# A change to a kernel

A Trainium2 kernel in raw Bass. Each change is traced through the code before it is run; then its result is given, and at the end why.

## The inputs

From the reference program:

~~~python
kernel_name = 'mk_seq_postln_d1_jaxref_r4_5cb9ad'
_drawn_inputs = setup_inputs
def setup_inputs(seed: int=0):
    np.random.seed(seed)
    _w = jnp.asarray
    def _L0_attn_setup():
        import jax, jax.numpy as jnp
        import numpy as np
        B, S, E, H = (2, 512, 256, 16)
        D = E // H
        key = jax.random.key(seed)
        ks = jax.random.split(key, 8)
        hidden_states = jax.random.normal(ks[0], (B, S, E), dtype=jnp.float32)
        Wq = jax.random.normal(ks[1], (E, E), dtype=jnp.float32) * 0.02
        Wk = jax.random.normal(ks[2], (E, E), dtype=jnp.float32) * 0.02
        Wv = jax.random.normal(ks[3], (E, E), dtype=jnp.float32) * 0.02
        bq = jnp.zeros((E,), jnp.float32)
        bk = jnp.zeros((E,), jnp.float32)
        bv = jnp.zeros((E,), jnp.float32)
        eye = jnp.eye(E, dtype=jnp.float32)
        Wfq = eye + jax.random.normal(ks[4], (E, E), dtype=jnp.float32) * 0.02
        Wfk = eye + jax.random.normal(ks[5], (E, E), dtype=jnp.float32) * 0.02
        bfq = jnp.zeros((E,), jnp.float32)
        bfk = jnp.zeros((E,), jnp.float32)
        return dict(hidden_states=hidden_states, Wq=Wq, bq=bq, Wk=Wk, bk=bk, Wv=Wv, bv=bv, Wfq=Wfq, bfq=bfq, Wfk=Wfk, bfk=bfk)
    _L0_attn_in = _L0_attn_setup()
    def _L0_ffn_setup():
        import jax, jax.numpy as jnp
        import numpy as np
        B, S, D, T = (4, 1024, 256, 8)
        key = jax.random.key(seed)
        k1, k2, k3, k4 = jax.random.split(key, 4)
        x = jax.random.normal(k1, (B, S, D), dtype=jnp.float32)
        tile_sigs = jax.random.normal(k2, (T, D), dtype=jnp.float32)
        bound = 1.0 / np.sqrt(D)
        W = jax.random.uniform(k3, (T, D, D), minval=-bound, maxval=bound, dtype=jnp.float32)
        b = jax.random.uniform(k4, (T, D), minval=-bound, maxval=bound, dtype=jnp.float32)
        return {'x': x, 'tile_sigs': tile_sigs, 'W': W, 'b': b}
    _L0_ffn_in = _L0_ffn_setup()
    _d = {'L0_attn_hidden_states': _L0_attn_in['hidden_states'], 'L0_attn_Wq': _L0_attn_in['Wq'], 'L0_attn_bq': _L0_attn_in['bq'], 'L0_attn_Wk': _L0_attn_in['Wk'], 'L0_attn_bk': _L0_attn_in['bk'], 'L0_attn_Wv': _L0_attn_in['Wv'], 'L0_attn_bv': _L0_attn_in['bv'], 'L0_attn_Wfq': _L0_attn_in['Wfq'], 'L0_attn_bfq': _L0_attn_in['bfq'], 'L0_attn_Wfk': _L0_attn_in['Wfk'], 'L0_attn_bfk': _L0_attn_in['bfk'], 'L0_ffn_tile_sigs': _L0_ffn_in['tile_sigs'], 'L0_ffn_W': _L0_ffn_in['W'], 'L0_ffn_b': _L0_ffn_in['b']}
    _x0 = _d['L0_attn_hidden_states']
    _d['L0_attn_hidden_states'] = jax.random.normal(jax.random.fold_in(jax.random.key(seed), 1), (4, 1024, 256), dtype=_x0.dtype)
    del _x0
    return _d
def setup_inputs(seed=0):
    import zlib
    import numpy as np
    out = dict(_drawn_inputs(seed))
    spreads = {'L0_attn_bq': (0.0, 0.8),
     'L0_attn_bk': (0.0, 0.723),
     'L0_attn_bv': (0.0, 0.1),
     'L0_attn_bfq': (0.0, 0.414),
     'L0_attn_bfk': (0.0, 0.8)}
    factors = {'L0_attn_Wq': 3.13, 'L0_attn_Wfq': 3.15}
    for name, (base, spread) in spreads.items():
        noise = np.random.default_rng([zlib.crc32(name.encode()), seed]).standard_normal(out[name].shape)
        drawn = base * np.exp(spread * noise) if base else spread * noise
        out[name] = jnp.asarray(drawn.astype(out[name].dtype))
    for name, factor in factors.items():
        out[name] = (out[name] * factor).astype(out[name].dtype)
    return out
~~~

## The kernel

This version passes the check below. Parts that the changes do not touch are left out, as marked.

~~~python
from contextlib import ExitStack
import concourse.bass as bass
from concourse import mybir
F32 = mybir.dt.float32
F32R = mybir.dt.float32r
F16 = mybir.dt.float16
I32 = mybir.dt.int32
ALU = mybir.AluOpType
ACT = mybir.ActivationFunctionType
AX = mybir.AxisListType.X
P = 128
HEADS = 16
EPS = 1e-5
BATCH = 8
CHUNK = 4
NT = 32
def front_slot(t):
    return 2 * t
def pair_slot(p):
    return 4 * p + 20
def ctx_slot(t):
    return pair_slot(t // 2) + (1 if t % 2 == 0 else 3)
def kv_slot(b):
    return front_slot(BATCH * b + BATCH - 1) + 5
def g_slot(t):
    b = t // BATCH
    return max(front_slot(t) + 3, kv_slot(b - 1) + 2 if b else 0)
GROUP_SIZES = [8, 4, 4, 4, 4, 4, 4]
GROUP_FIRST = [sum(GROUP_SIZES[:g]) for g in range(len(GROUP_SIZES))]
GROUP_MOST = max(GROUP_SIZES)
def group_slot(g):
    return pair_slot((GROUP_FIRST[g] + GROUP_SIZES[g]) // 2 - 1)
CUTS = [16, 24, 28, 32]
ROW_TILES = [8, 8, 4, 19]
PHASE_FIRST = [sum(ROW_TILES[:k]) for k in range(len(CUTS))]
WORD = 8
WORD_FIRST = [sum(-(-c // WORD) for c in ROW_TILES[:k]) for k in range(len(CUTS) + 1)]
EXPERT_TILES = 39
GROUP = 4
CUT_GROUP = [max(g for g in range(len(GROUP_SIZES)) if GROUP_FIRST[g] < c) for c in CUTS]
EARLY_SLOT = 72
PACED = 12
SLOTS = 150
def c_slot(n):
    return EARLY_SLOT + 2 * n if n < PACED else EARLY_SLOT + 2 * PACED + n - PACED
def group_of(n):
    return range(n - n % GROUP, min(n - n % GROUP + GROUP, EXPERT_TILES))
def ends_group(n):
    return n == group_of(n)[-1]
def group_cols(n):
    return slice(group_of(n)[0], group_of(n)[-1] + 1)
NORM_SLOTS = []
# ... lines 53 to 55 left out
def norm_slot(n):
    return NORM_SLOTS[n]
def at(slot_of, count, lag=0):
    out = {}
    for i in range(count):
        out.setdefault(slot_of(i) + lag, []).append(i)
    return out
def build(nc, x, xT, Wq, Wk, WfqT, WfkT, WvT, bq, bk, bv, bfq, bfk, sigsT, W, b, out):
    N, E = x.shape
    X = W.shape[0]
    BATCHES = 4
# ... lines 67 to 70 left out
    HW = E // HEADS
    HH = HEADS // 2
    KVW = P + HH
    ROW = E + 8
    REGION = N + P
    FILL = X * REGION
    WORDS = WORD_FIRST[-1]
    MOST = 24
    PAIRS = NT // 2
    XT_RING, X_RING, E_RING, ET_RING, Y_RING, XS_RING = 4, 16, 4, 11, 8, 8
    rows = nc.dram_tensor("routed_rows", (FILL + P, ROW), F32, kind="Internal").ap()
    with ExitStack() as ctx:
        def sb(name, shape, dt=F32):
            return ctx.enter_context(nc.sbuf_tensor(name, shape, dt))
        def sem(name):
            return ctx.enter_context(nc.semaphore(name))
        def sems(name, n):
            return [sem(f"{name}{i}") for i in range(n)]
        x_sb = sb("x_sb", [P, X_RING, E])
        xT_sb = sb("xT_sb", [P, 2, 2, CHUNK * P])
        xTs = sb("xTs", [P, XT_RING, 2, 2, P], F32R)
        w_sb = sb("w_sb", [P, 2, X * E])
        bias_sb = sb("bias_sb", [P, X * E])
        wkq = sb("wkq", [P, 2, 2, 2, E], F32R)
        wvT_sb = sb("wvT_sb", [P, 2, E])
        bk_row = sb("bk_row", [P, E])
        bq_row = sb("bq_row", [P, E])
        bv_row = sb("bv_row", [P, E])
        w_raw = sb("w_raw", [P, 4, 2, E])
        b_col = sb("b_col", [P, 2, 2])
        b_wide = sb("b_wide", [P, 2, 2, P])
        bf_row = sb("bf_row", [P, 2, E])
        ident = sb("ident", [P, P])
        head_mask = sb("head_mask", [P, HH])
        before = sb("before", [P, P], F16)
        ones = sb("ones", [P, P], F16)
        one_col = sb("one_col", [P, 1])
        ones_x = sb("ones_x", [P, X])
        eps = sb("eps", [P, 1])
        sigs = sb("sigs", [P, 2, X])
        sign_neg = sb("sign_neg", [P, 2, X])
        sign = sb("sign", [P, 2, X])
        iota_i = sb("iota_i", [P, 2 * X], I32)
        iota_j = sb("iota_j", [P, MOST], I32)
        j_f = sb("j_f", [P, MOST])
        falling = sb("falling", [P, GROUP_MOST, X])
        place_value = sb("place_value", [P, WORD])
        filler = sb("filler", [P, ROW])
        neg_s = sb("neg_s", [P, 3, 2, E])
        neg_max = sb("neg_max", [P, 3, 2])
        ek = sb("ek", [P, 2, E])
        zsum = sb("zsum", [P, 2])
        rz = sb("rz", [P, 2])
        ekn = sb("ekn", [P, E_RING, E])
        esum = sb("esum", [P, 2, E])
        gT_sb = sb("gT_sb", [P, 2, E])
        ksum = sb("ksum", [P, 2])
        kv_tmp = sb("kv_tmp", [P, 2, P])
        kvd = sb("kvd", [P, 2, 2, KVW])
        eq = sb("eq", [P, E_RING, E])
        eT_sb = sb("eT_sb", [P, ET_RING, 2, P])
        rden = sb("rden", [P, 2, 2, 2, HH])
        ctxn = sb("ctxn", [P, 2, 2, E])
        y = sb("y", [P, Y_RING, E])
        stats = sb("stats", [P, NT, 6])
        mv = sb("mv", [P, NT, 2])
        lnv = sb("lnv", [P, NT])
        rstd = sb("rstd", [P, NT])
        nmr = sb("nmr", [P, NT])
        x1 = sb("x1", [P, NT, ROW])
        x1T = sb("x1T", [P, 2, 2, 2, P])
        best = sb("best", [P, GROUP_MOST])
        is_best = sb("is_best", [P, GROUP_MOST, X])
        first = sb("first", [P, GROUP_MOST])
        onehot = sb("onehot", [P, 2, 1 + GROUP_MOST, X], F16)
        at_row = sb("at_row", [P, GROUP_MOST, X])
        row_of = sb("row_of", [P, NT], I32)
        count_i = sb("count_i", [P, X], I32)
        tiles_i = sb("tiles_i", [P, X], I32)
        tiles_f = sb("tiles_f", [P, X])
        taken = sb("taken", [P, X])
        avail = sb("avail", [P, X])
        tile_end = sb("tile_end", [P, X])
        used = sb("used", [P, X])
        base = sb("base", [P, X + 1])
        skip = sb("skip", [P, X])
        past = sb("past", [P, MOST, X])
        skipped = sb("skipped", [P, MOST, X])
        off_f = sb("off_f", [P, MOST])
        exp_f = sb("exp_f", [P, MOST])
        packed = sb("packed", [P, MOST])
        packed_f = sb("packed_f", [P, MOST // WORD])
        row_tab = sb("row_tab", [P, EXPERT_TILES + WORD], I32)
        expert_tab = sb("expert_tab", [P, WORDS], I32)
        pad_tab = sb("pad_tab", [P, X], I32)
        xs = sb("xs", [P, XS_RING, ROW])
        xs_id = sb("xs_id", [P, EXPERT_TILES], I32)
        xsT = sb("xsT", [P, 4, 2, P])
        yc = sb("yc", [P, Y_RING, E])
        c_stats = sb("c_stats", [P, EXPERT_TILES, 6])
        c_mv = sb("c_mv", [P, EXPERT_TILES, 2])
        c_lnv = sb("c_lnv", [P, EXPERT_TILES])
        c_rstd = sb("c_rstd", [P, EXPERT_TILES])
        c_nmr = sb("c_nmr", [P, EXPERT_TILES])
        o_sb = sb("o_sb", [P, Y_RING, E])
        assert X ** WORD <= 1 << 24
        low = [ctx.enter_context(nc.psum_tensor(f"bank{i}", [P, 512], F32)) for i in range(3)]
        pair_banks = ctx.enter_context(nc.psum_tensor("pair_banks", [P, 2, 512], F32))
        high = [ctx.enter_context(nc.psum_tensor(f"bank{i}", [P, 512], F32)) for i in range(5, 8)]
        bank = low + [pair_banks[:, i, :] for i in range(2)] + high
        fold_ps, fold_row_ps = bank[2][:, :], bank[6][:, 0:E]
        proj_ps = [bank[i][:, :].rearrange("p (k e) -> p k e", k=2) for i in range(2)]
        eT_ps = bank[2][:, 0:E].rearrange("p (c t) -> p c t", c=2)
        ctx_pair = pair_banks[:, :, 0:2 * KVW].rearrange("p t (h e) -> p t h e", h=2)
        x1T_ps = bank[5][:, :].rearrange("p (t c n) -> p t c n", t=2, c=2)
        score_ps = bank[6][:, 0:GROUP_MOST * X].rearrange("p (t e) -> p t e", t=GROUP_MOST)
        rank_ps = bank[6][:, GROUP_MOST * X:2 * GROUP_MOST * X].rearrange("p (t e) -> p t e", t=GROUP_MOST)
        count_ps = bank[6][:, 2 * GROUP_MOST * X:2 * GROUP_MOST * X + X]
        gT_ps = bank[7][:, :].rearrange("p (c e) -> p c e", c=2)
        kv_ps = bank[7][:, 0:E].rearrange("p (h e) -> p h e", h=2)
        ksum_ps = bank[7][:, E:E + 2]
        def f_bank(n):
            return n % 2 if n < PHASE_FIRST[-1] else (0, 1, 3)[n % 3]
        def xsT_bank(n):
            return (2, 7)[n % 2] if n < PHASE_FIRST[-1] else (2, 7, 4)[n % 3]
        def last_in_bank(bank_of, n):
            same = [m for m in range(n) if bank_of(m) == bank_of(n)]
            return same[-1] if same else None
        def f_ps(n):
            return bank[f_bank(n)][:, 0:E]
        def xsT_ps(n):
            return bank[xsT_bank(n)][:, 0:E].rearrange("p (c t) -> p c t", c=2)
        wk_loaded, wq_loaded, wv_loaded = sem("wk_loaded"), sem("wq_loaded"), sem("wv_loaded")
        sigs_loaded, wx_loaded, fill_stored = sem("sigs_loaded"), sem("wx_loaded"), sem("fill_stored")
        ones_ready, consts, consts_v = sem("ones_ready"), sem("consts"), sem("consts_v")
        sign_step, sign_ready, prep, w_ready = sem("sign_step"), sem("sign_ready"), sem("prep"), sem("w_ready")
        b_widened, fold_ready, fold_high, fold_saved = sem("b_widened"), sem("fold_ready"), sem("fold_high"), sem("fold_saved")
        xT_loaded, x_loaded = sems("xT_loaded", 2), sems("x_loaded", X_RING // CHUNK)
        xTs_high, xTs_ready = sem("xTs_high"), sem("xTs_ready")
        proj_ready, neg_ready, exp_ready = sem("proj_ready"), sem("neg_ready"), sem("exp_ready")
        rz_ready, ekn_ready, g_done, esum_ready = sem("rz_ready"), sem("ekn_ready"), sem("g_done"), sem("esum_ready")
        gT_saved, kv_ready, ksum_ready = sem("gT_saved"), sem("kv_ready"), sem("ksum_ready")
        kv_biased, kvd_ready = sem("kv_biased"), sem("kvd_ready")
        eT_ready, eT_saved, ctx_ready = sem("eT_ready"), sem("eT_saved"), sem("ctx_ready")
        rden_ready, ctxn_ready, y_ready = sem("rden_ready"), sem("ctxn_ready"), sem("y_ready")
        stats_ready, mv_ready, lnv_ready = sem("stats_ready"), sem("mv_ready"), sem("lnv_ready")
        rstd_ready, nmr_ready, x1_ready = sem("rstd_ready"), sem("nmr_ready"), sem("x1_ready")
        x1T_ready, x1T_saved, scored = sem("x1T_ready"), sem("x1T_saved"), sem("scored")
        best_ready, is_best_ready, ranked_best = sem("best_ready"), sem("is_best_ready"), sem("ranked_best")
        first_ready, onehot_ready, rank_ready = sem("first_ready"), sem("onehot_ready"), sem("rank_ready")
        at_row_ready, row_ready, carry_ready = sem("at_row_ready"), sem("row_ready"), sem("carry_ready")
        rows_stored = sems("rows_stored", len(CUTS))
        count_ready, count_read, table_step = sem("count_ready"), sem("count_read"), sem("table_step")
        row_tab_ready, expert_tab_ready = sem("row_tab_ready"), sem("expert_tab_ready")
        pads_ready, pads_stored = sem("pads_ready"), sem("pads_stored")
        xs_loaded, xs_id_saved = sems("xs_loaded", XS_RING), sem("xs_id_saved")
        xsT_ready, xsT_saved = sem("xsT_ready"), sem("xsT_saved")
        f_ready, f_biased, f_stats, f_mv = sem("f_ready"), sem("f_biased"), sem("f_stats"), sem("f_mv")
        f_lnv, f_rstd, f_nmr, f_normed = sem("f_lnv"), sem("f_rstd"), sem("f_nmr"), sem("f_normed")
        out_stored = sems("out_stored", Y_RING)
        CONSTS = 11 + WORD
        def halves(ap):
            return ap.rearrange("(c p) w -> p c w", c=2)
        def in_all(ap):
            return ap.rearrange("(o w) -> o w", o=1).to_broadcast([P, ap.shape[0]])
        def pair_of(p):
            return slice(2 * p, 2 * p + 2)
        def ring_pair(p, ring):
            return slice(2 * p % ring, 2 * p % ring + 2)
        def esums(t):
            return t // BATCH * (BATCH - 1) + max(t % BATCH, 1)
        def phase_of(cut_list, t):
            return min(k for k, cut in enumerate(cut_list) if t < cut)
        def expert_phase(n):
            return max(k for k, first_n in enumerate(PHASE_FIRST) if first_n <= n)
        def starts_word(n):
            return (n - PHASE_FIRST[expert_phase(n)]) % WORD == 0
        def load_experts(engine, n):
            k = expert_phase(n)
            engine.wait_ge(expert_tab_ready, k + 1)
            w = WORD_FIRST[k] + (n - PHASE_FIRST[k]) // WORD
            return engine.value_load(expert_tab[0:1, w:w + 1], min_val=0, max_val=X ** WORD - 1)
        def expert_columns(word, n):
            bits, i = X.bit_length() - 1, (n - PHASE_FIRST[expert_phase(n)]) % WORD
            return bass.ds(((word >> (bits * i)) & (X - 1)) * E, E)
        def projected(t):
            return t + 2 if t else 1
        splits = at(front_slot, NT, -3)
        fronts, ctxs = at(front_slot, NT), at(ctx_slot, NT)
        pairs = at(pair_slot, PAIRS)
        groups = at(group_slot, len(GROUP_SIZES))
        gs, kvs = at(g_slot, NT), at(kv_slot, BATCHES)
        tiles_c, norms_c = at(c_slot, EXPERT_TILES), at(norm_slot, EXPERT_TILES)
        cut_at = {group_slot(g): k for k, g in enumerate(CUT_GROUP)}
        def scatter_slot(t):
            g = max(g for g in range(len(GROUP_SIZES)) if GROUP_FIRST[g] <= t)
            return group_slot(g) + 15 + t - GROUP_FIRST[g]
        scatters = at(scatter_slot, NT)
        block = ctx.enter_context(nc.Block())
        @block.sync
        def _(sp):
            def load_xT(c):
                if c >= 2:
                    sp.wait_ge(xTs_ready, CHUNK * (c - 1))
                sp.dma_start(xT_sb[:, c % 2, :, :], halves(xT[:, c * CHUNK * P:(c + 1) * CHUNK * P])
                             ).then_inc(xT_loaded[c % 2], 16)
            def load_x(c):
                ring = X_RING // CHUNK
                if c >= ring:
                    sp.wait_ge(y_ready, CHUNK // 2 * (c - ring + 1))
                sp.dma_start(x_sb[:, c % ring * CHUNK:c % ring * CHUNK + CHUNK, :],
                             x[c * CHUNK * P:(c + 1) * CHUNK * P, :].rearrange("(t p) e -> p t e", p=P)
                             ).then_inc(x_loaded[c % ring], 16)
            sp.dma_start(w_raw[:, 0], halves(Wk)).then_inc(wk_loaded, 16)
            sp.dma_start(w_raw[:, 1], halves(WfkT)).then_inc(wk_loaded, 16)
            load_xT(0)
            sp.dma_start(w_raw[:, 2], halves(Wq)).then_inc(wq_loaded, 16)
            sp.dma_start(w_raw[:, 3], halves(WfqT)).then_inc(wq_loaded, 16)
            load_x(0)
            load_xT(1)
            load_x(1)
            sp.dma_start(sigs[:, :, :], halves(sigsT)).then_inc(sigs_loaded, 16)
            sp.dma_start(wvT_sb[:, :, :], halves(WvT)).then_inc(wv_loaded, 16)
            sp.dma_start(bv_row[:, :], in_all(bv)).then_inc(wv_loaded, 16)
            for c in range(2, NT // CHUNK):
                load_xT(c)
                load_x(c)
                if c == 3:
                    for h in range(2):
                        sp.dma_start(w_sb[:, h, :].rearrange("p (x e) -> p x e", x=X),
                                     W[:, h * P:(h + 1) * P, :].rearrange("x p e -> p x e")).then_inc(wx_loaded, 16)
                if c == 4:
                    sp.dma_start(bias_sb[:, :], in_all(b.rearrange("x e -> (x e)"))).then_inc(wx_loaded, 16)
            def first_rows(n, count):
                return nc.values_load_multi_w_load_instructions(
                    row_tab[0:1, n:n + count], engines=[mybir.EngineType.SP], min_val=0, max_val=FILL)[1]
            for k, (first_n, count) in enumerate(zip(PHASE_FIRST, ROW_TILES)):
                last = k == len(CUTS) - 1
                if last:
                    sp.wait_ge(pads_ready, 1)
                    for e in range(X):
                        end = sp.value_load(pad_tab[0:1, e:e + 1], min_val=0, max_val=FILL)
                        sp.dma_start(rows[bass.ds(end, P), :], filler[:, :]).then_inc(pads_stored, 16)
                sp.wait_ge(row_tab_ready, k + 1)
                for n in range(first_n, first_n + count):
                    if n % GROUP == 0:
                        start = first_rows(n, GROUP)
                    if n == first_n:
                        sp.wait_ge(rows_stored[k], 16 * (CUTS[k] - (CUTS[k - 1] if k else 0)))
                        if last:
                            sp.wait_ge(pads_stored, 16 * X)
                            sp.wait_ge(fill_stored, 16)
                    if n >= XS_RING and n % GROUP == 0:
                        sp.wait_ge(xs_id_saved, n // GROUP - XS_RING // GROUP + 1)
                    sp.dma_start(xs[:, n % XS_RING, :], rows[bass.ds(start[n % GROUP], P), :]
                                 ).then_inc(xs_loaded[n % XS_RING], 16)
            for slot in range(Y_RING):
                sp.wait_ge(out_stored[slot], 16 * len(range(slot, EXPERT_TILES, Y_RING)))
        @block.gpsimd
        def _(pool):
            pool.memset(ones[:, :], 1.0).then_inc(ones_ready, 1)
            pool.memset(ident[:, :], 0.0).then_inc(consts, 1)
            pool.memset(head_mask[:, :], 1.0).then_inc(consts, 1)
            pool.memset(before[:, :], 1.0).then_inc(consts, 1)
            pool.memset(eps[:, :], EPS).then_inc(consts, 1)
            pool.memset(one_col[:, :], 1.0).then_inc(consts, 1)
            pool.memset(ones_x[:, :], 1.0).then_inc(consts, 1)
            pool.memset(base[:, X:X + 1], float(FILL // P)).then_inc(consts, 1)
            for i in range(WORD):
                pool.memset(place_value[:, i:i + 1], float(X ** i)).then_inc(consts, 1)
            pool.iota(iota_j[:, :], pattern=[[1, MOST]], base=0, channel_multiplier=0).then_inc(consts, 1)
            pool.iota(iota_i[:, 0:X], pattern=[[-1, X]], base=X, channel_multiplier=0).then_inc(consts, 1)
            pool.iota(iota_i[:, X:2 * X], pattern=[[REGION // P, X]], base=0, channel_multiplier=0).then_inc(consts, 1)
            pool.memset(filler[:, :], 0.0).then_inc(consts, 1)
            pool.wait_ge(consts, CONSTS)
            pool.affine_select(out=ident[:, :], in_=ident[:, :], compare_op=ALU.not_equal, fill=1.0, base=0,
                               pattern=[[-1, P]], channel_multiplier=1).then_inc(consts_v, 1)
            pool.affine_select(out=before[:, :], in_=before[:, :], compare_op=ALU.is_ge, fill=0.0, base=-1,
                               pattern=[[1, P]], channel_multiplier=-1).then_inc(consts_v, 1)
            pool.affine_select(out=head_mask[:, :], in_=head_mask[:, :], compare_op=ALU.is_ge, fill=0.0, base=0,
                               pattern=[[-HW, HH]], channel_multiplier=1).then_inc(consts_v, 1)
            pool.iota(filler[:, E:E + 1].bitcast(I32), pattern=[[0, 1]], base=N,
                      channel_multiplier=0).then_inc(consts_v, 1)
            pool.memset(x1[:, :, E:ROW], 0.0).then_inc(consts_v, 1)
            pool.wait_ge(consts_v, 5)
            pool.affine_select(out=head_mask[:, :], in_=head_mask[:, :], compare_op=ALU.is_ge, fill=0.0,
                               base=HW - 1, pattern=[[HW, HH]], channel_multiplier=-1).then_inc(consts_v, 1)
            pool.iota(x1[:, :, E].bitcast(I32), pattern=[[P, NT]], base=0, channel_multiplier=1).then_inc(consts_v, 1)
            pool.dma_start(rows[FILL:FILL + P, :], filler[:, :]).then_inc(fill_stored, 16)
            last_row, last_token = pool.to_reg(FILL + P - 1), pool.to_reg(N - 1)
            pool.wait_ge(consts_v, 7)
            def expert_weights(c):
                pool.wait_ge(wx_loaded, 48)
                v = w_sb[:, c, :].rearrange("p (x e) -> p x e", x=X)[:, :, c * P:(c + 1) * P]
                pool.tensor_tensor(v, v, ident[:, None, :].to_broadcast([P, X, P]), ALU.add).then_inc(w_ready, 1)
            def sum_keys(t):
                b, k = divmod(t, BATCH)
                if k == 0:
                    return
                if k == 1:
                    if b >= 2:
                        pool.wait_ge(kv_ready, b - 1)
                    first_in = ekn[:, (t - 1) % E_RING, :]
                else:
                    pool.wait_ge(esum_ready, esums(t) - 1)
                    first_in = esum[:, b % 2, :]
                pool.wait_ge(ekn_ready, t + 1)
                pool.tensor_tensor(esum[:, b % 2, :], first_in, ekn[:, t % E_RING, :], ALU.add).then_inc(esum_ready, 1)
            def scatter_x1(t):
                g = max(g for g in range(len(GROUP_SIZES)) if GROUP_FIRST[g] <= t)
                pool.wait_ge(row_ready, g + 1)
                pool.wait_ge(x1_ready, t + 1)
                pool.indirect_dma_start(
                    out=rows, out_offset=bass.IndirectOffsetOnAxis(ap=row_of[:, t:t + 1], axis=0),
                    in_=x1[:, t, :], in_offset=None, bounds_check=last_row,
                    oob_is_err=False).then_inc(rows_stored[phase_of(CUTS, t)], 16)
            def scatter_out(n):
                pool.wait_ge(xs_id_saved, n // GROUP + 1)
                pool.wait_ge(f_normed, n + 1)
                pool.indirect_dma_start(
                    out=out, out_offset=bass.IndirectOffsetOnAxis(ap=xs_id[:, n:n + 1], axis=0),
                    in_=o_sb[:, n % Y_RING, :], in_offset=None, bounds_check=last_token,
                    oob_is_err=False).then_inc(out_stored[n % Y_RING], 16)
            for S in range(SLOTS):
                for t in fronts.get(S - 3, ()):
                    sum_keys(t)
                if S in (36, 38):
                    expert_weights((S - 36) // 2)
                for t in scatters.get(S, ()):
                    scatter_x1(t)
                for n in norms_c.get(S, ()):
                    scatter_out(n)
        @block.scalar
        def _(act):
            act.dma_start(b_col[:, 0], bk).then_inc(wk_loaded, 16)
            act.dma_start(bf_row[:, 0], in_all(bfk)).then_inc(wk_loaded, 16)
            act.dma_start(b_col[:, 1], bq).then_inc(wq_loaded, 16)
            act.dma_start(bf_row[:, 1], in_all(bfq)).then_inc(wq_loaded, 16)
            act.preload_act_table_set("natural_log_exp_and_others")
            def save_eT(t):
                act.wait_ge(eT_ready, t + 1)
                if t >= ET_RING:
                    act.wait_ge(ctx_ready, t - ET_RING + 1)
                act.copy(eT_sb[:, t % ET_RING], eT_ps).then_inc(eT_saved, 1)
            def scale_keys(t):
                act.wait_ge(rz_ready, t + 1)
                if t >= E_RING:
                    act.wait_ge(g_done, t - E_RING + 1)
                    act.wait_ge(esum_ready, esums(t - E_RING))
                act.activation(ekn[:, t % E_RING, :], ek[:, t % 2, :], ACT.Copy,
                               scale=rz[:, t % 2:t % 2 + 1]).then_inc(ekn_ready, 1)
            def deviations(p):
                act.wait_ge(mv_ready, p + 1)
                act.activation(lnv[:, pair_of(p)], mv[:, pair_of(p), 1], ACT.Ln, bias=eps[:, 0:1]).then_inc(lnv_ready, 1)
                act.wait_ge(lnv_ready, p + 1)
                act.activation(rstd[:, pair_of(p)], lnv[:, pair_of(p)], ACT.Exp, scale=-0.5).then_inc(rstd_ready, 1)
            def save_x1T(p):
                act.wait_ge(x1T_ready, p + 1)
                if p >= 2:
                    act.wait_ge(scored, p - 1)
                act.copy(x1T[:, p % 2], x1T_ps).then_inc(x1T_saved, 1)
            def save_gT(b):
                act.wait_ge(g_done, BATCH * (b + 1))
                if b:
                    act.wait_ge(kv_ready, b)
                act.copy(gT_sb[:, :, :], gT_ps).then_inc(gT_saved, 1)
            def normalise(t):
                act.wait_ge(nmr_ready, t // 2 + 1)
                act.activation(x1[:, t, 0:E], y[:, t % Y_RING, :], ACT.Identity, scale=rstd[:, t:t + 1],
                               bias=nmr[:, t:t + 1]).then_inc(x1_ready, 1)
            def key_exponents(t):
                act.wait_ge(neg_ready, 2 * t + 1)
                act.activation(ek[:, t % 2, :], neg_s[:, t % 3, 0, :], ACT.Exp, scale=-1.0,
                               bias=neg_max[:, t % 3, 0:1], accum_out=zsum[:, t % 2:t % 2 + 1]).then_inc(exp_ready, 1)
            def query_exponents(t):
                act.wait_ge(neg_ready, 2 * t + 2)
                if t >= E_RING:
                    act.wait_ge(eT_ready, t - E_RING + 1)
                act.activation(eq[:, t % E_RING, :], neg_s[:, t % 3, 1, :], ACT.Exp, scale=-1.0,
                               bias=neg_max[:, t % 3, 1:2]).then_inc(exp_ready, 1)
            def save_xsT(n):
                act.wait_ge(xsT_ready, n + 1)
                if n >= 4:
                    act.wait_ge(f_ready, n - 3)
                act.copy(xsT[:, n % 4], xsT_ps(n)).then_inc(xsT_saved, 1)
                if ends_group(n):
                    first_n, last_n = group_of(n)[0], group_of(n)[-1]
                    act.copy(xs_id[:, group_cols(n)],
                             xs[:, first_n % XS_RING:last_n % XS_RING + 1, E].bitcast(I32)).then_inc(xs_id_saved, 1)
            def expert_deviations(n):
                cols = group_cols(n)
                act.wait_ge(f_mv, n // GROUP + 1)
                act.activation(c_lnv[:, cols], c_mv[:, cols, 1], ACT.Ln, bias=eps[:, 0:1]).then_inc(f_lnv, 1)
                act.wait_ge(f_lnv, n // GROUP + 1)
                act.activation(c_rstd[:, cols], c_lnv[:, cols], ACT.Exp, scale=-0.5).then_inc(f_rstd, 1)
            def normalise_expert(n):
                slot = n % Y_RING
                act.wait_ge(f_nmr, n // GROUP + 1)
                if n >= Y_RING:
                    act.wait_ge(out_stored[slot], 16 * (n // Y_RING))
                act.activation(o_sb[:, slot, :], yc[:, slot, :], ACT.Identity, scale=c_rstd[:, n:n + 1],
                               bias=c_nmr[:, n:n + 1]).then_inc(f_normed, 1)
            act.wait_ge(consts_v, 7)
            for S in range(SLOTS):
                for p in pairs.get(S - 7, ()):
                    deviations(p)
                for t in fronts.get(S - 1, ()):
                    scale_keys(t)
                for t in fronts.get(S - 3, ()):
                    save_eT(t)
                for p in pairs.get(S - 10, ()):
                    save_x1T(p)
                for b in kvs.get(S + 1, ()):
                    save_gT(b)
                for p in pairs.get(S - 8, ()):
                    normalise(2 * p)
                    normalise(2 * p + 1)
                for t in fronts.get(S, ()):
                    key_exponents(t)
                    query_exponents(t)
                for n in tiles_c.get(S - 1, ()):
                    save_xsT(n)
                for n in tiles_c.get(S - 5, ()):
                    if ends_group(n):
                        expert_deviations(n)
                for n in norms_c.get(S, ()):
                    normalise_expert(n)
        @block.vector
        def _(dve):
            def widen(i, loaded):
                dve.wait_ge(loaded, 64)
                dve.tensor_copy(b_wide[:, i], b_col[:, i, :, None].to_broadcast([P, 2, P])).then_inc(b_widened, 1)
            def save_fold(i, row):
                wc = wkq[:, :, :, i, :]
                fold = fold_ps.rearrange("p (c f) -> p c f", c=2)
                dve.wait_ge(fold_ready, 2 * i + 1)
                dve.tensor_copy(wc[:, 0], fold).then_inc(fold_high, 1)
                dve.wait_ge(fold_high, i + 1)
                dve.tensor_tensor(wc[:, 1], fold, wc[:, 0], ALU.subtract).then_inc(fold_saved, 1)
                dve.wait_ge(fold_ready, 2 * i + 2)
                dve.tensor_tensor(row[:, :], fold_row_ps, bf_row[:, i], ALU.add).then_inc(fold_saved, 1)
            def signs():
                dve.wait_ge(sigs_loaded, 16)
                dve.tensor_scalar(sign_neg[:, :, :], sigs[:, :, :], 0.0, None, ALU.is_lt).then_inc(sign_step, 1)
                dve.wait_ge(sign_step, 1)
                dve.scalar_tensor_tensor(out=sign[:, :, :].rearrange("p c x -> p (c x)"),
                                         in0=sigs[:, :, :].rearrange("p c x -> p (c x)"), scalar=0.0,
                                         in1=sign_neg[:, :, :].rearrange("p c x -> p (c x)"), op0=ALU.is_gt,
                                         op1=ALU.subtract).then_inc(sign_ready, 1)
            def tables_start():
                dve.tensor_copy(falling[:, :, :], iota_i[:, None, 0:X].to_broadcast([P, GROUP_MOST, X])).then_inc(prep, 1)
                dve.tensor_copy(onehot[:, 0, 0, :], iota_i[:, X:2 * X]).then_inc(prep, 1)
                dve.tensor_copy(taken[:, :], iota_i[:, X:2 * X]).then_inc(prep, 1)
                dve.tensor_copy(j_f[:, :], iota_j[:, :]).then_inc(prep, 1)
            def split(t):
                part = xT_sb[:, t // CHUNK % 2, :, t % CHUNK * P:(t % CHUNK + 1) * P]
                if t % CHUNK == 0:
                    dve.wait_ge(xT_loaded[t // CHUNK % 2], 16 * (t // CHUNK // 2 + 1))
                if t >= XT_RING:
                    dve.wait_ge(proj_ready, t - XT_RING + 2)
                dve.tensor_copy(xTs[:, t % XT_RING, 0], part).then_inc(xTs_high, 1)
                dve.wait_ge(xTs_high, t + 1)
                dve.tensor_tensor(xTs[:, t % XT_RING, 1], part, xTs[:, t % XT_RING, 0],
                                  ALU.subtract).then_inc(xTs_ready, 1)
            def maximum(t, i):
                dve.wait_ge(proj_ready, projected(t) + (1 if i and not t else 0))
                if t >= 3:
                    dve.wait_ge(exp_ready, 2 * (t - 3) + 2)
                dve.tensor_tensor_reduce(neg_s[:, t % 3, i, :], proj_ps[t % 2][:, i, :], (bk_row, bq_row)[i][:, :],
                                         -1.0, 3.0e38, ALU.add, ALU.min,
                                         neg_max[:, t % 3, i:i + 1]).then_inc(neg_ready, 1)
            def key_scale(t):
                dve.wait_ge(exp_ready, 2 * t + 1)
                if t >= 2:
                    dve.wait_ge(ekn_ready, t - 1)
                dve.reciprocal(rz[:, t % 2:t % 2 + 1], zsum[:, t % 2:t % 2 + 1]).then_inc(rz_ready, 1)
# ... lines 547 to 566 left out
            def denominators(p):
                dve.wait_ge(ctx_ready, 2 * p + 2)
                dve.reciprocal(rden[:, p % 2], ctx_pair[:, :, :, P:KVW]).then_inc(rden_ready, 1)
            def divide(p):
                dve.wait_ge(rden_ready, p + 1)
                dve.tensor_tensor(ctxn[:, p % 2].rearrange("p t (h w) -> p (t h) w", w=HW),
                                  ctx_pair[:, :, :, 0:P],
                                  rden[:, p % 2].rearrange("p t c h -> p (t c h)")[:, :, None]
                                  .to_broadcast([P, 2 * HEADS, HW]), ALU.mult).then_inc(ctxn_ready, 1)
            def add_tokens(p):
                dve.wait_ge(ctxn_ready, p + 1)
                if 2 * p >= Y_RING:
                    dve.wait_ge(x1_ready, 2 * p + 2 - Y_RING)
                dve.tensor_tensor(y[:, ring_pair(p, Y_RING), :], ctxn[:, p % 2], x_sb[:, ring_pair(p, X_RING), :],
                                  ALU.add).then_inc(y_ready, 1)
            def statistics(t):
                dve.wait_ge(y_ready, t // 2 + 1)
                dve.bn_stats(stats[:, t, :], y[:, t % Y_RING, :]).then_inc(stats_ready, 1)
            def moments(p):
                dve.wait_ge(stats_ready, 2 * p + 2)
                dve.bn_aggr(mv[:, 2 * p, :], stats[:, 2 * p, :])
                dve.bn_aggr(mv[:, 2 * p + 1, :], stats[:, 2 * p + 1, :]).then_inc(mv_ready, 1)
            def shifts(p):
                dve.wait_ge(rstd_ready, p + 1)
                dve.scalar_tensor_tensor(out=nmr[:, pair_of(p)], in0=mv[:, pair_of(p), 0], scalar=-1.0,
                                         in1=rstd[:, pair_of(p)], op0=ALU.mult, op1=ALU.mult).then_inc(nmr_ready, 1)
# ... lines 593 to 628 left out
            def step(instruction):
                table_steps[0] += 1
                instruction.then_inc(table_step, 1)
            def stepped():
                dve.wait_ge(table_step, table_steps[0])
# ... lines 634 to 703 left out
            def add_bias(n, word):
                dve.wait_ge(f_ready, n + 1)
                if n >= Y_RING:
                    dve.wait_ge(f_normed, n - Y_RING + 1)
                dve.tensor_tensor(yc[:, n % Y_RING, :], f_ps(n), bias_sb[:, expert_columns(word, n)],
                                  ALU.add).then_inc(f_biased, 1)
            def expert_shifts(n):
                cols = group_cols(n)
                dve.wait_ge(f_rstd, n // GROUP + 1)
                dve.scalar_tensor_tensor(out=c_nmr[:, cols], in0=c_mv[:, cols, 0], scalar=-1.0,
                                         in1=c_rstd[:, cols], op0=ALU.mult, op1=ALU.mult).then_inc(f_nmr, 1)
            def expert_statistics(n):
                dve.wait_ge(f_biased, n + 1)
                dve.bn_stats(c_stats[:, n, :], yc[:, n % Y_RING, :]).then_inc(f_stats, 1)
            def expert_moments(n):
                for i in group_of(n):
                    dve.wait_ge(f_stats, i + 1)
                    last = dve.bn_aggr(c_mv[:, i, :], c_stats[:, i, :])
                last.then_inc(f_mv, 1)
# ... lines 723 to 790 left out
        def _(pe):
            def fold(i, loaded):
                pe.wait_ge(loaded, 64)
                for c in range(2):
                    for m in range(2):
                        last = pe.matmul(fold_ps[:, c * E:(c + 1) * E], w_raw[:, 2 * i, m, c * P:(c + 1) * P],
                                         w_raw[:, 2 * i + 1, m, :], start=(m == 0), stop=(m == 1))
                last.then_inc(fold_ready, 1)
                pe.wait_ge(b_widened, i + 1)
                for m in range(2):
                    last = pe.matmul(fold_row_ps, b_wide[:, i, m, :], w_raw[:, 2 * i + 1, m, :],
                                     start=(m == 0), stop=(m == 1))
                last.then_inc(fold_ready, 1)
            def keep_warm(count):
                for _ in range(count):
                    pe.matmul(bank[2][:, :], ones[:, :], ones[:, None, :].to_broadcast([P, 4, P]),
                              start=True, stop=True)
            def project(t, part):
                pe.wait_ge(xTs_ready, t + 1)
                if t >= 2:
                    pe.wait_ge(neg_ready, 2 * (t - 2) + 2)
                for xi, wi in ((0, 0), (0, 1), (1, 0)):
                    for c in range(2):
                        last = pe.matmul(proj_ps[t % 2][:, part, :], xTs[:, t % XT_RING, xi, c, :],
                                         wkq[:, wi, c, part, :], start=(xi + wi + c == 0), stop=((xi, c) == (1, 1)))
                last.then_inc(proj_ready, 1)
# ... lines 817 to 842 left out
            def query_transposes(t):
                pe.wait_ge(exp_ready, 2 * t + 2)
                if t:
                    pe.wait_ge(eT_saved, t)
                for c in range(2):
                    last = pe.transpose(eT_ps[:, c, :], eq[:, t % E_RING, c * P:(c + 1) * P], ident[:, :])
                last.then_inc(eT_ready, 1)
            def contexts(t):
                pe.wait_ge(eT_saved, t + 1)
                if t >= 2:
                    pe.wait_ge(ctxn_ready, t // 2)
                if t % BATCH == 0:
                    pe.wait_ge(kvd_ready, 3 * (t // BATCH + 1))
                for h in range(2):
                    last = pe.matmul(ctx_pair[:, t % 2, h, :], eT_sb[:, t % ET_RING, h, :],
                                     kvd[:, t // BATCH % 2, h, :], start=True, stop=True)
                last.then_inc(ctx_ready, 1)
            def token_transposes(p):
                pe.wait_ge(x1_ready, 2 * p + 2)
                if p:
                    pe.wait_ge(x1T_saved, p)
                for t in range(2):
                    for c in range(2):
                        last = pe.transpose(x1T_ps[:, t, c, :], x1[:, 2 * p + t, c * P:(c + 1) * P], ident[:, :])
                last.then_inc(x1T_ready, 1)
            def scores(p):
                g = max(g for g in range(len(GROUP_SIZES)) if GROUP_FIRST[g] <= 2 * p)
                pe.wait_ge(x1T_saved, p + 1)
                if p == 0:
                    pe.wait_ge(sign_ready, 1)
                if g:
                    pe.wait_ge(at_row_ready, g)
                counted = len([k for k in range(len(CUTS)) if group_slot(CUT_GROUP[k]) + 15 < pair_slot(p) + 11])
                if counted:
                    pe.wait_ge(count_read, counted)
                for t in range(2):
                    for c in range(2):
                        last = pe.matmul(score_ps[:, 2 * p + t - GROUP_FIRST[g], :], x1T[:, p % 2, t, c, :],
                                         sign[:, c, :], start=(c == 0), stop=(c == 1))
                last.then_inc(scored, 1)
            def ranks(g):
                size = GROUP_SIZES[g]
                hot = onehot[:, g % 2]
                pe.wait_ge(onehot_ready, g + 1)
                if g == 0:
                    pe.wait_ge(prep, 4)
                else:
                    pe.wait_ge(carry_ready, g)
                pe.matmul(rank_ps[:, 0:size, :], before[:, :], hot[:, 1:1 + size, :], start=True, stop=False)
                for i in range(size - 1):
                    pe.matmul(rank_ps[:, i + 1:size, :], ones[:, :],
                              hot[:, 1 + i:2 + i, :].to_broadcast([P, size - 1 - i, X]), start=False, stop=False)
                pe.matmul(rank_ps[:, 0:size, :], ones[:, :], hot[:, 0:1, :].to_broadcast([P, size, X]),
                          start=False, stop=True).then_inc(rank_ready, 1)
            def counts(k):
                g = CUT_GROUP[k]
                pe.wait_ge(carry_ready, g + 1)
                pe.wait_ge(at_row_ready, g + 1)
                pe.matmul(count_ps, ones[:, :], onehot[:, 1 - g % 2, 0, :], start=True, stop=True
                          ).then_inc(count_ready, 1)
            def expert_transposes(n):
                pe.wait_ge(xs_loaded[n % XS_RING], 16 * (n // XS_RING + 1))
                m = last_in_bank(xsT_bank, n)
                if m is not None:
                    pe.wait_ge(xsT_saved, m + 1)
                elif xsT_bank(n) == 7:
                    pe.wait_ge(kv_biased, 2 * BATCHES)
                elif xsT_bank(n) == 2:
                    pe.wait_ge(eT_saved, NT)
                else:
                    pe.wait_ge(ctxn_ready, PAIRS)
                for c in range(2):
                    last = pe.transpose(xsT_ps(n)[:, c, :], xs[:, n % XS_RING, c * P:(c + 1) * P], ident[:, :])
                last.then_inc(xsT_ready, 1)
            def expert_products(n, word):
                pe.wait_ge(xsT_saved, n + 1)
                m = last_in_bank(f_bank, n)
                if m is not None:
                    pe.wait_ge(f_biased, m + 1)
                elif f_bank(n) < 2:
                    pe.wait_ge(neg_ready, 2 * NT)
                else:
                    pe.wait_ge(ctxn_ready, PAIRS)
                for c in range(2):
                    last = pe.matmul(f_ps(n), xsT[:, n % 4, c, :], w_sb[:, c, expert_columns(word, n)],
                                     start=(c == 0), stop=(c == 1))
                last.then_inc(f_ready, 1)
            pe.wait_ge(ones_ready, 1)
            keep_warm(9)
            fold(0, wk_loaded)
            pe.wait_ge(fold_saved, 1)
            project(0, 0)
            pe.wait_ge(fold_saved, 2)
            fold(1, wq_loaded)
            pe.wait_ge(fold_saved, 4)
            pe.wait_ge(neg_ready, 1)
            project(0, 1)
            pe.wait_ge(consts_v, 7)
            word = None
            for S in range(SLOTS):
                for t in fronts.get(S, ()):
                    if t:
                        project(t, slice(0, 2))
                for t in gs.get(S, ()):
                    key_products(t)
                for t in fronts.get(S - 3, ()):
                    query_transposes(t)
                for t in ctxs.get(S, ()):
                    contexts(t)
                for p in pairs.get(S - 9, ()):
                    token_transposes(p)
                for p in pairs.get(S - 11, ()):
                    scores(p)
                for b in kvs.get(S, ()):
                    key_values(b)
                for g in groups.get(S - 13, ()):
                    ranks(g)
                if S - 15 in cut_at:
                    counts(cut_at[S - 15])
                for n in tiles_c.get(S, ()):
                    if n == 0:
                        pe.wait_ge(w_ready, 2)
                    expert_transposes(n)
                for n in tiles_c.get(S - 2, ()):
                    if starts_word(n):
                        word = load_experts(pe, n)
                    expert_products(n, word)
def kernel(**inputs):
    import numpy as np
    import concourse.bacc as bacc
    from concourse.bass_utils import run_bass_kernel_spmd
    a = {k.split("_", 2)[2]: np.asarray(v) for k, v in inputs.items()}
    B, S, E = a["hidden_states"].shape
    flat = a["hidden_states"].reshape(B * S, E)
    laid = {
        "x": flat, "xT": flat.T,
        "Wq": a["Wq"], "Wk": a["Wk"],
        "WfqT": a["Wfq"].T, "WfkT": a["Wfk"].T,
        "WvT": a["Wv"].T,
        "bq": a["bq"].reshape(2, P).T, "bk": a["bk"].reshape(2, P).T, "bv": a["bv"], "bfq": a["bfq"], "bfk": a["bfk"],
        "sigsT": a["tile_sigs"].T, "W": a["W"], "b": a["b"],
    }
    laid = {k: np.ascontiguousarray(v) for k, v in laid.items()}
    nc = bacc.Bacc("TRN2", target_bir_lowering=False, num_devices=1)
    aps = {k: nc.dram_tensor(f"in_{k}", v.shape, mybir.dt.from_np(v.dtype), kind="ExternalInput").ap()
           for k, v in laid.items()}
    out = nc.dram_tensor("out", (B * S, E), F32, kind="ExternalOutput").ap()
    build(nc, out=out, **aps)
    r = run_bass_kernel_spmd(nc, [{f"in_{k}": v for k, v in laid.items()}], core_ids=[0])
    return r.results[0]["out"].reshape(B, S, E)
~~~

## The check

Each version is built for the chip and then run in the instruction-level simulator with its race detector on. The run must end, and the outputs must be finite and agree with the reference within bounds. A version can fail by a data race, a semaphore race, a deadlock, NaN or inf, wrong values, a read of memory that it has not written, or a refusal by the build. The simulator fills memory that was never written with NaN and refuses most reads of bytes that still belong to an earlier tile.

## Change 1, to the kernel above

~~~diff
--- before.py
+++ after.py
@@ -295,11 +295,11 @@
             for c in range(2, NT // CHUNK):
                 load_xT(c)
                 load_x(c)
-                if c == 3:
+                if c == 2:
                     for h in range(2):
                         sp.dma_start(w_sb[:, h, :].rearrange("p (x e) -> p x e", x=X),
                                      W[:, h * P:(h + 1) * P, :].rearrange("x p e -> p x e")).then_inc(wx_loaded, 16)
-                if c == 4:
+                if c == 3:
                     sp.dma_start(bias_sb[:, :], in_all(b.rearrange("x e -> (x e)"))).then_inc(wx_loaded, 16)
             def first_rows(n, count):
                 return nc.values_load_multi_w_load_instructions(
@@ -360,7 +360,7 @@
             last_row, last_token = pool.to_reg(FILL + P - 1), pool.to_reg(N - 1)
             pool.wait_ge(consts_v, 7)
             def expert_weights(c):
-                pool.wait_ge(wx_loaded, 48)
+                pool.wait_ge(wx_loaded, 32)
                 v = w_sb[:, c, :].rearrange("p (x e) -> p x e", x=X)[:, :, c * P:(c + 1) * P]
                 pool.tensor_tensor(v, v, ident[:, None, :].to_broadcast([P, X, P]), ALU.add).then_inc(w_ready, 1)
             def sum_keys(t):
@@ -394,8 +394,8 @@
             for S in range(SLOTS):
                 for t in fronts.get(S - 3, ()):
                     sum_keys(t)
-                if S in (36, 38):
-                    expert_weights((S - 36) // 2)
+                if S in (18, 20):
+                    expert_weights((S - 18) // 2)
                 for t in scatters.get(S, ()):
                     scatter_x1(t)
                 for n in norms_c.get(S, ()):
@@ -961,6 +961,7 @@
                     counts(cut_at[S - 15])
                 for n in tiles_c.get(S, ()):
                     if n == 0:
+                        pe.wait_ge(wx_loaded, 48)
                         pe.wait_ge(w_ready, 2)
                     expert_transposes(n)
                 for n in tiles_c.get(S - 2, ()):
~~~

### Trace

1. The hunks, in order.
   - SP loop: the two `w_sb` loads move from `c == 3` to `c == 2`, and the `bias_sb` load moves from `c == 4` to `c == 3`. All three increment `wx_loaded` by 16.
   - Pool `expert_weights`: the wait on `wx_loaded` drops from 48 to 32.
   - Pool loop: `expert_weights(0)` and `expert_weights(1)` move from slots 36 and 38 to slots 18 and 20.
   - PE: before the first `expert_transposes`, `pe.wait_ge(wx_loaded, 48)` is added ahead of `w_ready`.

2. SP issue order after the change. At c=2, `load_xT(2)` waits `xTs_ready` 4, and `load_x(2)` has no wait, since 2 is below the ring of 16/4 = 4. Then W half 0 and W half 1 are issued (128 partitions × 8 × 256 × 4 bytes, 1 MiB each). At c=3, `load_xT(3)` waits `xTs_ready` 8, `load_x(3)` has no wait, and the bias load is issued. The last trip, c=7, touches none of the three.

3. Can SP stall for ever now? `xTs_ready` 4 and 8 come from `split(3)` and `split(7)` on DVE, at slots 3 and 11. Splits from t=4 need `proj_ready` from PE. The printed front-end waits lead through `neg_ready`, `exp_ready` and `ekn_ready`, none of which needs `w_ready`. Pool waiting at slot 18 holds back `esum_ready` for later tiles only, and the W loads it needs are issued after `xTs_ready` 4. No cycle appears in these lines.

4. Pool at slot 18. `sum_keys(t)` runs at S = 2t+3, so the last one before slot 18 is t=7 at S=17, after `ekn_ready` 8. Then `pool.wait_ge(wx_loaded, 32)` guards an in-place read and write of `w_sb[:, 0, ...]`; at slot 20 the same wait guards `w_sb[:, 1, ...]`. `ident` is finished, because Pool already passed `consts_v` 7.

5. Which increments can make up 32? Three DMAs give 16 each, 48 in all. The old wait of 48 needed every one of them. The value 32 stands for W half 0 and W half 1 only if the bias load contributes nothing before both halves have landed.

6. Does anything hold the bias load until then? Between the W issue and the bias issue SP has one blocking line, `sp.wait_ge(xTs_ready, CHUNK * (c - 1))`, which is 8. That counts DVE splits of xT tiles 0 to 7, loaded by `load_xT(0)` and `load_xT(1)`, and says nothing of W. SP has no wait on `wx_loaded`. Nor must the bias load wait for Pool: reaching slot 18 needs `ekn_ready` 8, a point past `split(7)`, so the bias load may already be in flight.

7. Could the shared SP queue order them? The Trainium skill's DMA page says completion is not FIFO per issuing engine: the engines finish independently, each posting its own +1. It warns specifically that when two DMAs in flight share one semaphore, a threshold can pass before the earlier DMA has fully landed, because the later one's completions fill the count. Here, for example, 16 from half 0, 10 from half 1 and 6 from bias make 32 with half 1 unfinished. Increments from different DMAs can therefore meet the wait.

8. The consequence for data: on such a schedule `expert_weights` reads and rewrites `w_sb` while a W load still writes it. That follows from the same ambiguous count; the wait itself is the first thing at fault.

9. The added PE wait. 48 is the full total, so it is unambiguous. It precedes all expert matmuls, covering off-diagonal `w_sb` blocks. `add_bias` on DVE waits `f_ready`, posted by PE after that wait, so `bias_sb` is covered. `w_ready` 2 covers both Pool adds. The final consumers are sound; they do not repair Pool's earlier wait.

10. Other moved reads: `w_sb` and `bias_sb` have their own storage, and no printed line uses either before these loads. The operands of the Pool add keep their shapes and dtype, so the printed lines give no new ground for refusal. The left-out `key_products`, `key_values`, `place`, `route` and `tables` are not needed for this finding.

11. Ranking. The wait at 32 with a third, unordered incrementer of `wx_loaded` holds on every schedule as an ordering fault. The overlapping `w_sb` access and any wrong values occur only on some. The forecast is a semaphore race at Pool's `wx_loaded` wait.

Verdict before the run: it fails with a semaphore race (chance of passing: 6 in 100).

### Result

The version failed with a semaphore race.

~~~text
SemaphoreRace: Pool (I-852) waits for semaphore $104 wx_loaded >= 32, which can be met by SP (I-66) (incremented it to 16), SP (I-67) (incremented it to 32) and also by SP (I-67) (incremented it to 32), SP (I-71) (incremented it to 48): on hardware the wait may pass after either.
~~~

## Trying a fix

Steps 5 to 7 found this fault: Pool's wait (I-852) for wx_loaded >= 32 can be met by SP's W halves (I-66, I-67), or with increments of I-71, the bias load that brings the count to 48. The repair gives the bias load its own semaphore, waited for on PE.

~~~diff
--- before.py
+++ after.py
@@ -203,4 +203,5 @@
         wk_loaded, wq_loaded, wv_loaded = sem("wk_loaded"), sem("wq_loaded"), sem("wv_loaded")
         sigs_loaded, wx_loaded, fill_stored = sem("sigs_loaded"), sem("wx_loaded"), sem("fill_stored")
+        bias_loaded = sem("bias_loaded")
         ones_ready, consts, consts_v = sem("ones_ready"), sem("consts"), sem("consts_v")
         sign_step, sign_ready, prep, w_ready = sem("sign_step"), sem("sign_ready"), sem("prep"), sem("w_ready")
@@ -301,5 +302,5 @@
                                      W[:, h * P:(h + 1) * P, :].rearrange("x p e -> p x e")).then_inc(wx_loaded, 16)
                 if c == 3:
-                    sp.dma_start(bias_sb[:, :], in_all(b.rearrange("x e -> (x e)"))).then_inc(wx_loaded, 16)
+                    sp.dma_start(bias_sb[:, :], in_all(b.rearrange("x e -> (x e)"))).then_inc(bias_loaded, 16)
             def first_rows(n, count):
                 return nc.values_load_multi_w_load_instructions(
@@ -962,5 +963,6 @@
                 for n in tiles_c.get(S, ()):
                     if n == 0:
-                        pe.wait_ge(wx_loaded, 48)
+                        pe.wait_ge(wx_loaded, 32)
+                        pe.wait_ge(bias_loaded, 16)
                         pe.wait_ge(w_ready, 2)
                     expert_transposes(n)
~~~

With the bias load gone from wx_loaded, only the two W halves increment it, so 32 is their full total. PE waits for bias_loaded at 16 before it can post f_ready, which still orders the bias read in add_bias. The risks are one more semaphore and a left-out line that still waits for wx_loaded at 48, which would deadlock; neither looks likely. Chance of passing: 92 in 100.

The patched version passed the check.

The run confirms that the patched version passes; it was not run on a chip. The patch cures the fault: 32 is now the full total of `wx_loaded`, and both earlier moves stay. It gives up no overlap. Its `pe.wait_ge(wx_loaded, 32)` is more than needed, since `w_ready` at 2 already follows Pool's two waits for 32. The forecast's doubt about a left-out wait for 48 did not come true.

## Why change 1 failed

A wait below the total of a semaphore that several DMAs increment is sound only if the increments it leaves out are ordered after the wait, or after the increments it counts. The bias load was ordered after neither. The warning on shared counts is in the Trainium skill's DMA page. Before the change the wait was 48, the total of all three loads.

A run on a chip could give wrong values: Pool may pass early, then read and rewrite `w_sb` blocks that a W load is still writing. That outcome was not run.

The trace in hindsight. The forecast was right. Steps 5 to 7 decided it, and they hold. Step 9's view of the consumers on PE and DVE fits the patched version, which keeps a wait for the bias at the same place. The run that passed settles the doubt over the moved Pool slots and the SP waits, in the simulator: the patched version keeps both. Step 3's freedom from a cycle rested on printed lines only, with `key_products` left out; the run that passed bears it out.

To carry over. When a wait is lowered below the total of a semaphore that several DMAs increment, check that each increment it leaves out is ordered after the wait, or after the increments it counts; otherwise that increment can fill its count.
